# Last batch: normalisation tail split between VectorE and a ScalarE/GpSimd pair, with the order of the final stores

A Trainium2 kernel in raw Bass, reviewed for correctness before it was run.

## The reference

~~~python
import numpy as np
import jax
import jax.numpy as jnp
def _softmax(x, axis=-1):
    return jax.nn.softmax(x, axis=axis)
def _gelu(x):
    return jax.nn.gelu(x, approximate=True)
def _silu(x):
    return jax.nn.silu(x)
def _sigmoid(x):
    return jax.nn.sigmoid(x)
def _layernorm(x, axis=-1, eps=1e-05):
    m = jnp.mean(x, axis=axis, keepdims=True)
    v = jnp.var(x, axis=axis, keepdims=True)
    return (x - m) / jnp.sqrt(v + eps)
def _scatter_add(tgt, idx, src, axis=0):
    return tgt.at[idx].add(src)
def _segment_sum(src, seg, n):
    return jax.ops.segment_sum(src, seg, n)
kernel_name = 'mk_cond_seq_d1_seqx_r4_b5667f'
def setup_inputs(seed: int=0):
    np.random.seed(seed)
    _w = jnp.asarray
    def _rec_inputs():
        import jax
        import jax.numpy as jnp
        _rk = jax.random.key(seed)
        x = -1.528e-05 + 0.9999 * jax.random.normal(jax.random.fold_in(_rk, 1), (4, 512, 512), jnp.float32)
        _lenS = 512 - jax.random.randint(jax.random.fold_in(_rk, 7), (4,), 0, max(1, 512 // 4) + 1, jnp.int32)
        _lenS2 = 512 - jax.random.randint(jax.random.fold_in(_rk, 8), (4,), 0, max(1, 512 // 4) + 1, jnp.int32)
        itok_B_1_2 = jax.random.randint(jax.random.fold_in(_rk, 11), (4,), 1, 3, jnp.int32)
        return (x, itok_B_1_2)
    x, itok_B_1_2 = _rec_inputs()
    def _L0_cond_setup():
        import jax, jax.numpy as jnp
        import numpy as np
        B, S, H = (8, 512, 512)
        BN = 256
        E = 3
        LN_EPS = 1e-05
        key = jax.random.key(seed)
        ks = jax.random.split(key, 8)
        stream = jax.random.randint(ks[0], (B,), 0, E, dtype=jnp.int32)
        hidden_states = jax.random.normal(ks[1], (B, S, H), dtype=jnp.float32)
        W_down = jax.random.normal(ks[2], (E, H, BN), dtype=jnp.float32) * 0.02
        b_down = jnp.zeros((E, BN), dtype=jnp.float32)
        W_up = jax.random.normal(ks[3], (E, BN, H), dtype=jnp.float32) * 0.02
        b_up = jnp.zeros((E, H), dtype=jnp.float32)
        ln_w = jnp.ones((E, H), dtype=jnp.float32)
        ln_b = jnp.zeros((E, H), dtype=jnp.float32)
        return {'stream': stream, 'hidden_states': hidden_states, 'W_down': W_down, 'b_down': b_down, 'W_up': W_up, 'b_up': b_up, 'ln_w': ln_w, 'ln_b': ln_b}
    _L0_cond_all = _L0_cond_setup()
    _L0_cond_in = {k: v for k, v in _L0_cond_all.items() if k in ('W_down', 'b_down', 'W_up', 'b_up', 'ln_w', 'ln_b')}
    del _L0_cond_all
    return {'x': x, 'itok_B_1_2': itok_B_1_2, 'L0_cond_W_down': _L0_cond_in['W_down'], 'L0_cond_b_down': _L0_cond_in['b_down'], 'L0_cond_W_up': _L0_cond_in['W_up'], 'L0_cond_b_up': _L0_cond_in['b_up'], 'L0_cond_ln_w': _L0_cond_in['ln_w'], 'L0_cond_ln_b': _L0_cond_in['ln_b']}
def reference(x, itok_B_1_2, L0_cond_W_down, L0_cond_b_down, L0_cond_W_up, L0_cond_b_up, L0_cond_ln_w, L0_cond_ln_b):
    import jax
    import jax.numpy as jnp
    def _L0_cond_ref(stream, hidden_states, W_down, b_down, W_up, b_up, ln_w, ln_b):
        import jax, jax.numpy as jnp
        import numpy as np
        B, S, H = (8, 512, 512)
        BN = 256
        E = 3
        LN_EPS = 1e-05
        Wd = W_down[stream]
        bd = b_down[stream]
        Wu = W_up[stream]
        bu = b_up[stream]
        g = ln_w[stream]
        b = ln_b[stream]
        residual = hidden_states
        h = jnp.einsum('bsh,bhk->bsk', hidden_states, Wd) + bd[:, None, :]
        h = jax.nn.gelu(h, approximate=False)
        h = jnp.einsum('bsk,bkh->bsh', h, Wu) + bu[:, None, :]
        h = residual + h
        mean = jnp.mean(h, axis=-1, keepdims=True)
        var = jnp.mean(jnp.square(h - mean), axis=-1, keepdims=True)
        h = (h - mean) * jax.lax.rsqrt(var + LN_EPS)
        return h * g[:, None, :] + b[:, None, :]
    x = _L0_cond_ref(itok_B_1_2, x, L0_cond_W_down, L0_cond_b_down, L0_cond_W_up, L0_cond_b_up, L0_cond_ln_w, L0_cond_ln_b)
    return x
_drawn_inputs = setup_inputs
def setup_inputs(seed=0):
    import zlib
    import numpy as np
    out = dict(_drawn_inputs(seed))
    spreads = {'L0_cond_b_down': (0.0, 0.416),
     'L0_cond_b_up': (0.0, 0.1),
     'L0_cond_ln_w': (1.0, 0.2),
     'L0_cond_ln_b': (0.0, 0.1)}
    factors = {}
    for name, (base, spread) in spreads.items():
        noise = np.random.default_rng([zlib.crc32(name.encode()), seed]).standard_normal(out[name].shape)
        drawn = base * np.exp(spread * noise) if base else spread * noise
        out[name] = jnp.asarray(drawn.astype(out[name].dtype))
    for name, factor in factors.items():
        out[name] = (out[name] * factor).astype(out[name].dtype)
    return out
~~~

## The kernel before

This version passed the check below.

~~~python
from contextlib import ExitStack
import concourse.bass as bass
from concourse import mybir
F32 = mybir.dt.float32
F32R = mybir.dt.float32r
ACT = mybir.ActivationFunctionType
ALU = mybir.AluOpType
P = 128
WARM_UP_PRODUCTS = 12
EPS = 1e-5
DMA = 16
BIAS_PAD = 64
def conditional_adapter_kernel(
    nc: bass.Bass,
    x_cols: bass.AP,
    expert_of_batch: bass.AP,
    weights: bass.AP,
    ln_rows: bass.AP,
    out: bass.AP,
):
    B, _, KT, S = x_cols.shape
    H = KT * P
    BN = (weights.shape[2] - BIAS_PAD) // (2 * KT * P) * P
    JT = BN // P
    TT = S // P
    HALF = KT // 2
    BIAS0 = KT * BN
    WD_END = BIAS0 + 8
    WU0 = BIAS0 + BIAS_PAD
    WROW = WU0 + JT * H
    assert WROW == weights.shape[2] and JT + KT <= 8
    assert (B, KT, JT, TT) == (4, 4, 2, 4) and H <= 512 and S <= 512
    out_rows = out.rearrange("b (p t) h -> b p t h", t=TT)
    LAST = B - 1
    with ExitStack() as ctx:
        def sb(name, shape, dt=F32):
            return ctx.enter_context(nc.sbuf_tensor(name, shape, dt, align_bytes=64))
        def sem(name):
            return ctx.enter_context(nc.semaphore(name))
        x_raw = sb("x_raw", [P, B, KT, S])
        w_raw = sb("w_raw", [P, B, WROW])
        ln_gb = sb("ln_gb", [P, B, 2, H])
        x_res = sb("x_res", [P, 2, KT, S])
        x_hi = sb("x_hi", [P, 2, KT, S], F32R)
        x_lo = sb("x_lo", [P, 2, KT, S], F32R)
        wd_hi = sb("wd_hi", [P, 2, KT, BN], F32R)
        wd_lo = sb("wd_lo", [P, 2, KT, BN], F32R)
        wu_hi = sb("wu_hi", [P, 2, JT, H], F32R)
        wu_lo = sb("wu_lo", [P, 2, JT, H], F32R)
        hid_hi = sb("hid_hi", [P, 2, JT, S], F32R)
        hid_lo = sb("hid_lo", [P, 2, JT, S], F32R)
        result = sb("result", [P, 2, TT, H])
        stats = sb("stats", [P, 2, TT, 6])
        mean_var = sb("mean_var", [P, 2, TT, 2])
        var_eps = sb("var_eps", [P, 2, TT])
        rstd = sb("rstd", [P, 2, TT])
        minus_half = sb("minus_half", [P, TT])
        ident = sb("ident", [P, P])
        hid_ps = ctx.enter_context(nc.psum_tensor("hid_ps", [P, 2, JT, S], F32))
        y_ps = ctx.enter_context(nc.psum_tensor("y_ps", [P, TT, H], F32))
        def raw_wd(b, k0, k1):
            return w_raw[:, b, k0 * BN:k1 * BN].rearrange("q (k n) -> q k n", n=BN)
        def raw_wu(b, j0, j1):
            return w_raw[:, b, WU0 + j0 * H:WU0 + j1 * H].rearrange("q (j n) -> q j n", n=H)
        def bias_down(b, j):
            return w_raw[:, b, BIAS0 + j:BIAS0 + j + 1]
        def bias_up(b, k):
            return w_raw[:, b, BIAS0 + JT + k:BIAS0 + JT + k + 1]
        x_in = [[sem(f"x_in{b}{c}") for c in range(2)] for b in range(B)]
        first_wd_in = [sem(f"first_wd_in{c}") for c in range(2)]
        wd_in = [first_wd_in[1]] + [sem(f"wd_in{b}") for b in range(1, B)]
        wu_in = [sem(f"wu_in{b}") for b in range(B)]
        ln_in = [sem(f"ln_in{b}") for b in range(B)]
        stored = [[sem(f"stored{b}{c}") for c in range(2)] for b in range(LAST)]
        stored_last = [sem(f"stored_last{t}") for t in range(TT)]
        ident_zero = sem("ident_zero")
        ident_done = sem("ident_done")
        half_done = sem("half_done")
        first_wd_lo_done = sem("first_wd_lo_done")
        wd_lo_done = sem("wd_lo_done")
        wu_lo_done = sem("wu_lo_done")
        x_lo_done = sem("x_lo_done")
        rstd_done = sem("rstd_done")
        shifted = sem("shifted")
        first_wd_hi_done = sem("first_wd_hi_done")
        wd_hi_done = sem("wd_hi_done")
        wu_hi_done = sem("wu_hi_done")
        x_hi_done = sem("x_hi_done")
        x_res_done = sem("x_res_done")
        hid_hi_done = sem("hid_hi_done")
        hid_done = sem("hid_done")
        scaled = sem("scaled")
        early_x_hi_done = sem("early_x_hi_done")
        early_x_lo_done = sem("early_x_lo_done")
        hid_lo_done = sem("hid_lo_done")
        stats_done = sem("stats_done")
        mean_done = sem("mean_done")
        var_done = sem("var_done")
        centred = sem("centred")
        norm_done = sem("norm_done")
        last_norm_done = sem("last_norm_done")
        hid_ps_done = sem("hid_ps_done")
        res_placed = sem("res_placed")
        y_done = sem("y_done")
        EARLY = KT + HALF
        def psum_of_half(half):
            return LAST % 2 if half == 0 else 1 - LAST % 2
        def half_tokens(half):
            return slice(half * S // 2, (half + 1) * S // 2)
        SHARED_T = 1
        LAST_ON_DVE = [t for t in range(TT) if t != SHARED_T]
        block = ctx.enter_context(nc.Block())
        @block.sync
        def _(sp):
            expert = [sp.value_load(expert_of_batch[0:1, 0:1], min_val=0, max_val=weights.shape[0] - 1)]
            def row_of(b):
                return weights[bass.ds(expert[b], 1), :, :].rearrange("e q n -> (e q) n")
            def load_x(b, c):
                ks = slice(HALF * c, HALF * (c + 1))
                sp.dma_start(x_raw[:, b, ks, :], x_cols[b, :, ks, :]).then_inc(x_in[b][c], DMA)
            def load_wd(b):
                sp.dma_start(w_raw[:, b, 0:WD_END], row_of(b)[:, 0:WD_END]).then_inc(wd_in[b], DMA)
            def load_wu(b):
                sp.dma_start(w_raw[:, b, WU0:WROW], row_of(b)[:, WU0:WROW]).then_inc(wu_in[b], DMA)
            def load_ln(b):
                sp.dma_start(ln_gb[:, b, :, :].rearrange("q a h -> q (a h)"),
                             ln_rows[bass.ds(expert[b], 1), :].to_broadcast([P, 2 * H])).then_inc(ln_in[b], DMA)
            def store(b):
                for c in range(2):
                    ts = slice(2 * c, 2 * c + 2)
                    sp.wait_ge(norm_done, TT * b + 2 * c + 2)
                    sp.dma_start(out_rows[b, :, ts, :], result[:, b % 2, ts, :]).then_inc(stored[b][c], DMA)
            sp.dma_start(w_raw[:, 0, 0:HALF * BN], row_of(0)[:, 0:HALF * BN]).then_inc(first_wd_in[0], DMA)
            sp.dma_start(w_raw[:, 0, HALF * BN:WD_END], row_of(0)[:, HALF * BN:WD_END]).then_inc(first_wd_in[1], DMA)
            load_x(0, 1)
            load_wu(0)
            load_x(1, 0)
            load_x(1, 1)
            _, others = nc.values_load_multi_w_load_instructions(
                expert_of_batch[0:1, 1:B], engines=(mybir.EngineType.SP,), min_val=0, max_val=weights.shape[0] - 1)
            expert.extend(others)
            for b in range(1, B):
                if b > 1:
                    load_x(b, 0)
                    load_x(b, 1)
                load_wd(b)
                load_wu(b)
                load_ln(b - 1)
            load_ln(LAST)
            for b in range(LAST):
                store(b)
            for t in range(TT):
                if t == SHARED_T:
                    sp.wait_ge(shifted, 1)
                else:
                    sp.wait_ge(last_norm_done, LAST_ON_DVE.index(t) + 1)
                sp.dma_start(out_rows[LAST, :, t, :], result[:, LAST % 2, t, :]).then_inc(stored_last[t], DMA)
            for b in range(LAST):
                for c in range(2):
                    sp.wait_ge(stored[b][c], DMA)
            for t in range(TT):
                sp.wait_ge(stored_last[t], DMA)
        @block.gpsimd
        def _(pool):
            def lo_x(b, k):
                pool.wait_ge(x_hi_done, 2 * (b - 1) + k // HALF)
                nc.gpsimd.tensor_tensor(x_lo[:, b % 2, k, :], x_raw[:, b, k, :], x_hi[:, b % 2, k, :].bitcast(F32),
                                        ALU.subtract).then_inc(x_lo_done, 1)
            def lo_wd(b, c):
                pool.wait_ge(wd_hi_done, b)
                p, k0, k1 = b % 2, HALF * c, HALF * (c + 1)
                nc.gpsimd.tensor_tensor(wd_lo[:, p, k0:k1, :], raw_wd(b, k0, k1), wd_hi[:, p, k0:k1, :].bitcast(F32),
                                        ALU.subtract).then_inc(wd_lo_done, 1)
            def lo_wu(b, j):
                pool.wait_ge(wu_hi_done, b + 1)
                nc.gpsimd.tensor_tensor(wu_lo[:, b % 2, j, :], raw_wu(b, j, j + 1)[:, 0, :],
                                        wu_hi[:, b % 2, j, :].bitcast(F32), ALU.subtract).then_inc(wu_lo_done, 1)
            def inverse_std(b, t0, t1):
                pool.wait_ge(var_done, TT * b + t1)
                nc.gpsimd.tensor_tensor(rstd[:, b % 2, t0:t1], var_eps[:, b % 2, t0:t1], minus_half[:, t0:t1],
                                        ALU.pow).then_inc(rstd_done, t1 - t0)
            nc.gpsimd.memset(ident[:], 0.0).then_inc(ident_zero, 1)
            nc.gpsimd.memset(minus_half[:], -0.5).then_inc(half_done, 1)
            pool.wait_ge(ident_zero, 1)
            nc.gpsimd.affine_select(out=ident[:], in_=ident[:], compare_op=ALU.not_equal, fill=1.0, base=0,
                                    pattern=[[-1, P]], channel_multiplier=1).then_inc(ident_done, 1)
            pool.wait_ge(half_done, 1)
            pool.wait_ge(first_wd_hi_done, 1)
            nc.gpsimd.tensor_tensor(wd_lo[:, 0, :, P:BN], raw_wd(0, 0, KT)[:, :, P:BN],
                                    wd_hi[:, 0, :, P:BN].bitcast(F32), ALU.subtract).then_inc(first_wd_lo_done, 1)
            for b in range(B):
                for j in range(JT):
                    lo_wu(b, j)
                if b < LAST:
                    if b:
                        lo_x(b + 1, 0)
                        lo_x(b + 1, 1)
                    if b:
                        lo_wd(b + 1, 0)
                    lo_x(b + 1, 2)
                    lo_x(b + 1, 3)
                    if not b:
                        lo_wd(b + 1, 0)
                    lo_wd(b + 1, 1)
                    inverse_std(b, 0, 2)
                    inverse_std(b, 2, TT)
            for t in range(3):
                inverse_std(LAST, t, t + 1)
            pool.wait_ge(scaled, 1)
            nc.gpsimd.tensor_tensor(result[:, LAST % 2, SHARED_T, :], result[:, LAST % 2, SHARED_T, :],
                                    ln_gb[:, LAST, 1, :], ALU.add).then_inc(shifted, 1)
            inverse_std(LAST, 3, TT)
        @block.scalar
        def _(act):
            def hi_x(b, c):
                p, ks = b % 2, slice(HALF * c, HALF * (c + 1))
                act.wait_ge(x_in[b][c], DMA)
                if b >= 2 and c == 0:
                    act.wait_ge(hid_ps_done, JT * (b - 1))
                nc.scalar.activation(x_hi[:, p, ks, :], x_raw[:, b, ks, :], ACT.Copy).then_inc(x_hi_done, 1)
            def hi_wd(b):
                act.wait_ge(wd_in[b], DMA)
                nc.scalar.activation(wd_hi[:, b % 2, :, :], raw_wd(b, 0, KT), ACT.Copy).then_inc(wd_hi_done, 1)
            def hi_wu(b):
                act.wait_ge(wu_in[b], DMA)
                if b >= 2:
                    act.wait_ge(y_done, TT * (b - 1))
                nc.scalar.activation(wu_hi[:, b % 2, :, :], raw_wu(b, 0, JT), ACT.Copy).then_inc(wu_hi_done, 1)
            def residual(b):
                act.wait_ge(wd_in[b], DMA)
                if b >= 2:
                    act.wait_ge(res_placed, TT * (b - 1))
                for k in range(KT):
                    act.wait_ge(x_in[b][k // HALF], DMA)
                    nc.scalar.activation(x_res[:, b % 2, k, :], x_raw[:, b, k, :], ACT.Identity,
                                         bias=bias_up(b, k)).then_inc(x_res_done, 1)
            def gelu(b, j):
                p = b % 2
                act.wait_ge(hid_ps_done, JT * b + j + 1)
                nc.scalar.activation(hid_hi[:, p, j, :], hid_ps[:, p, j, :], ACT.Gelu,
                                     bias=bias_down(b, j)).then_inc(hid_hi_done, 1)
                nc.scalar.activation(hid_ps[:, p, j, :], hid_ps[:, p, j, :], ACT.Gelu,
                                     bias=bias_down(b, j)).then_inc(hid_done, 1)
            def gelu_half(half, j):
                p, q, tokens = LAST % 2, psum_of_half(half), half_tokens(half)
                act.wait_ge(hid_ps_done, JT * (LAST + half) + j + 1)
                nc.scalar.activation(hid_hi[:, p, j, tokens], hid_ps[:, q, j, 0:S // 2], ACT.Gelu,
                                     bias=bias_down(LAST, j)).then_inc(hid_hi_done, 1)
                nc.scalar.activation(hid_ps[:, q, j, 0:S // 2], hid_ps[:, q, j, 0:S // 2], ACT.Gelu,
                                     bias=bias_down(LAST, j)).then_inc(hid_done, 1)
            act.dma_start(x_raw[:, 0, 0:HALF, :], x_cols[0, :, 0:HALF, :]).then_inc(x_in[0][0], DMA)
            nc.scalar.preload_act_table(ACT.Gelu)
            for c in range(2):
                act.wait_ge(first_wd_in[c], DMA)
            nc.scalar.activation(wd_hi[:, 0, :, P:BN], raw_wd(0, 0, KT)[:, :, P:BN],
                                 ACT.Copy).then_inc(first_wd_hi_done, 1)
            residual(0)
            gelu(0, 0)
            hi_wu(0)
            gelu(0, 1)
            hi_x(1, 1)
            hi_wd(1)
            for b in range(1, B):
                hi_wu(b)
                residual(b)
                if b < LAST:
                    hi_x(b + 1, 0)
                    hi_wd(b + 1)
                    gelu(b, 0)
                    gelu(b, 1)
                    hi_x(b + 1, 1)
            for half in range(2):
                for j in range(JT):
                    gelu_half(half, j)
            act.wait_ge(rstd_done, TT * LAST + SHARED_T + 1)
            act.wait_ge(centred, TT * LAST + SHARED_T + 1)
            nc.scalar.activation(result[:, LAST % 2, SHARED_T, :], y_ps[:, SHARED_T, :], ACT.Copy,
                                 scale=rstd[:, LAST % 2, SHARED_T:SHARED_T + 1]).then_inc(scaled, 1)
        @block.vector
        def _(dve):
            def split_x(b, k):
                p, n = b % 2, KT * b + k + 1
                dve.wait_ge(x_in[b][k // HALF], DMA)
                nc.vector.tensor_copy(x_hi[:, p, k, :], x_raw[:, b, k, :]).then_inc(early_x_hi_done, 1)
                dve.wait_ge(early_x_hi_done, n)
                nc.vector.tensor_tensor(x_lo[:, p, k, :], x_raw[:, b, k, :], x_hi[:, p, k, :].bitcast(F32),
                                        ALU.subtract).then_inc(early_x_lo_done, 1)
            def lo_hidden(b, j):
                p = b % 2
                dve.wait_ge(hid_done, JT * b + j + 1)
                nc.vector.tensor_tensor(hid_lo[:, p, j, :], hid_ps[:, p, j, :], hid_hi[:, p, j, :].bitcast(F32),
                                        ALU.subtract).then_inc(hid_lo_done, 1)
            def lo_hidden_half(half, j):
                p, q, tokens = LAST % 2, psum_of_half(half), half_tokens(half)
                dve.wait_ge(hid_done, JT * (LAST + half) + j + 1)
                nc.vector.tensor_tensor(hid_lo[:, p, j, tokens], hid_ps[:, q, j, 0:S // 2],
                                        hid_hi[:, p, j, tokens].bitcast(F32), ALU.subtract).then_inc(hid_lo_done, 1)
            def tile_stats(b, t):
                dve.wait_ge(y_done, TT * b + t + 1)
                nc.vector.bn_stats(stats[:, b % 2, t, :], y_ps[:, t, :]).then_inc(stats_done, 1)
            def moments(b, t):
                dve.wait_ge(stats_done, TT * b + t + 1)
                nc.vector.bn_aggr(mean_var[:, b % 2, t, :], stats[:, b % 2, t, :]).then_inc(mean_done, 1)
            def shift_var(b, t0, t1):
                dve.wait_ge(mean_done, TT * b + t1)
                nc.vector.tensor_scalar(var_eps[:, b % 2, t0:t1], mean_var[:, b % 2, t0:t1, 1], EPS, None,
                                        ALU.add).then_inc(var_done, t1 - t0)
            def centre(b, t):
                p = b % 2
                dve.wait_ge(mean_done, TT * b + t + 1)
                if t == 0:
                    dve.wait_ge(ln_in[b], DMA)
                nc.vector.scalar_tensor_tensor(out=y_ps[:, t, :], in0=y_ps[:, t, :], scalar=mean_var[:, p, t, 0:1],
                                               in1=ln_gb[:, b, 0, :], op0=ALU.subtract,
                                               op1=ALU.mult).then_inc(centred, 1)
            def finish(b, t):
                p, n = b % 2, TT * b + t + 1
                dve.wait_ge(rstd_done, n)
                dve.wait_ge(centred, n)
                if b >= 2:
                    dve.wait_ge(stored[b - 2][t // 2], DMA)
                nc.vector.scalar_tensor_tensor(out=result[:, p, t, :], in0=y_ps[:, t, :], scalar=rstd[:, p, t:t + 1],
                                               in1=ln_gb[:, b, 1, :], op0=ALU.mult, op1=ALU.add).then_inc(
                                                   last_norm_done if b == LAST else norm_done, 1)
            for k in range(KT):
                split_x(0, k)
            split_x(1, 0)
            for j in range(JT):
                lo_hidden(0, j)
            split_x(1, 1)
            for b in range(LAST):
                for t in range(0, TT, 2):
                    tile_stats(b, t)
                    tile_stats(b, t + 1)
                    moments(b, t)
                    moments(b, t + 1)
                    shift_var(b, t, t + 2)
                    centre(b, t)
                    centre(b, t + 1)
                if b + 1 < LAST:
                    finish(b, 0)
                    finish(b, 1)
                    lo_hidden(b + 1, 0)
                    finish(b, 2)
                    finish(b, 3)
                    lo_hidden(b + 1, 1)
                else:
                    finish(b, 0)
                    lo_hidden_half(0, 0)
                    finish(b, 1)
                    lo_hidden_half(0, 1)
                    finish(b, 2)
                    lo_hidden_half(1, 0)
                    finish(b, 3)
            for t in range(TT):
                tile_stats(LAST, t)
                moments(LAST, t)
                shift_var(LAST, t, t + 1)
                centre(LAST, t)
                if t in LAST_ON_DVE:
                    finish(LAST, t)
                if t == 0:
                    lo_hidden_half(1, 1)
        @block.tensor
        def _(pe):
            def warm_up():
                pe.wait_ge(ident_done, 1)
                for _ in range(WARM_UP_PRODUCTS):
                    nc.tensor.matmul(y_ps[:, 0, 0:P], ident[:], ident[:], start=True, stop=True)
            def down_whole(j):
                for k in range(KT):
                    if k % HALF == 0:
                        pe.wait_ge(x_in[0][k // HALF], DMA)
                        pe.wait_ge(first_wd_in[k // HALF], DMA)
                    last = nc.tensor.matmul(hid_ps[:, 0, j, :], raw_wd(0, k, k + 1)[:, 0, j * P:(j + 1) * P],
                                            x_raw[:, 0, k, :], start=(k == 0), stop=(k == KT - 1))
                last.then_inc(hid_ps_done, 1)
            def x_hi_ready(b, k):
                if KT * b + k < EARLY:
                    pe.wait_ge(early_x_hi_done, KT * b + k + 1)
                else:
                    pe.wait_ge(x_hi_done, 2 * (b - 1) + k // HALF)
            def x_lo_ready(b, k):
                if KT * b + k < EARLY:
                    pe.wait_ge(early_x_lo_done, KT * b + k + 1)
                else:
                    pe.wait_ge(x_lo_done, KT * (b - 1) + k + 1 - HALF)
            def wd_hi_ready(b):
                if b == 0:
                    pe.wait_ge(first_wd_hi_done, 1)
                else:
                    pe.wait_ge(wd_hi_done, b)
            def wd_lo_ready(b, k):
                if b == 0:
                    pe.wait_ge(first_wd_lo_done, 1)
                else:
                    pe.wait_ge(wd_lo_done, 2 * (b - 1) + k // HALF + 1)
            def down(b, j, first):
                p = b % 2
                cols = slice(j * P, (j + 1) * P)
                for k in range(KT):
                    if first:
                        wd_hi_ready(b)
                        x_hi_ready(b, k)
                    nc.tensor.matmul(hid_ps[:, p, j, :], wd_hi[:, p, k, cols], x_hi[:, p, k, :],
                                     start=(k == 0), stop=False)
                    if first:
                        x_lo_ready(b, k)
                    nc.tensor.matmul(hid_ps[:, p, j, :], wd_hi[:, p, k, cols], x_lo[:, p, k, :],
                                     start=False, stop=False)
                    if first:
                        wd_lo_ready(b, k)
                    last = nc.tensor.matmul(hid_ps[:, p, j, :], wd_lo[:, p, k, cols], x_hi[:, p, k, :],
                                            start=False, stop=(k == KT - 1))
                last.then_inc(hid_ps_done, 1)
            def down_half(half, j):
                b, p, q = LAST, LAST % 2, psum_of_half(half)
                cols = slice(j * P, (j + 1) * P)
                tokens = half_tokens(half)
                for k in range(KT):
                    if (half, j) == (0, 0):
                        wd_hi_ready(b)
                        x_hi_ready(b, k)
                    nc.tensor.matmul(hid_ps[:, q, j, 0:S // 2], wd_hi[:, p, k, cols], x_hi[:, p, k, tokens],
                                     start=(k == 0), stop=False)
                    if (half, j) == (0, 0):
                        x_lo_ready(b, k)
                    nc.tensor.matmul(hid_ps[:, q, j, 0:S // 2], wd_hi[:, p, k, cols], x_lo[:, p, k, tokens],
                                     start=False, stop=False)
                    if (half, j) == (0, 0):
                        wd_lo_ready(b, k)
                    last = nc.tensor.matmul(hid_ps[:, q, j, 0:S // 2], wd_lo[:, p, k, cols], x_hi[:, p, k, tokens],
                                            start=False, stop=(k == KT - 1))
                last.then_inc(hid_ps_done, 1)
            def place_residual(b, t):
                pe.wait_ge(x_res_done, KT * (b + 1))
                if b:
                    pe.wait_ge(norm_done, TT * (b - 1) + t + 1)
                for k in range(KT):
                    last = nc.tensor.matmul(y_ps[:, t, k * P:(k + 1) * P], x_res[:, b % 2, k, t * P:(t + 1) * P],
                                            ident[:], start=(k == 0), stop=False, is_transpose=True,
                                            skip_group_check=True)
                last.then_inc(res_placed, 1)
            def up(b, t, j):
                p = b % 2
                rows = slice(t * P, (t + 1) * P)
                n = JT * b + j + 1
                if b == LAST and t >= 2:
                    n += JT
                if t == 0 or (t == 2 and b == LAST):
                    pe.wait_ge(hid_hi_done, n)
                    pe.wait_ge(wu_hi_done, b + 1)
                    pe.wait_ge(wu_lo_done, JT * b + j + 1)
                nc.tensor.matmul(y_ps[:, t, :], hid_hi[:, p, j, rows], wu_hi[:, p, j, :],
                                 start=False, stop=False, skip_group_check=True)
                nc.tensor.matmul(y_ps[:, t, :], hid_hi[:, p, j, rows], wu_lo[:, p, j, :],
                                 start=False, stop=False, skip_group_check=True)
                if t == 0 or (t == 2 and b == LAST):
                    pe.wait_ge(hid_lo_done, n)
                last = nc.tensor.matmul(y_ps[:, t, :], hid_lo[:, p, j, rows], wu_hi[:, p, j, :],
                                        start=False, stop=(j == JT - 1), skip_group_check=True)
                if j == JT - 1:
                    last.then_inc(y_done, 1)
            warm_up()
            for b in range(LAST):
                if b == 0:
                    down_whole(0)
                else:
                    down(b, 0, True)
                down(b, 1, b == 0)
                for t in range(TT if b == 0 else 2):
                    place_residual(b, t)
                for t, j in [(0, 0), (1, 0), (0, 1), (1, 1)]:
                    up(b, t, j)
                for t in range(2, TT):
                    if b:
                        place_residual(b, t)
                    for j in range(JT):
                        up(b, t, j)
            down_half(0, 0)
            down_half(0, 1)
            down_half(1, 0)
            place_residual(LAST, 0)
            place_residual(LAST, 1)
            up(LAST, 0, 0)
            up(LAST, 0, 1)
            down_half(1, 1)
            up(LAST, 1, 0)
            up(LAST, 1, 1)
            for t in range(2, TT):
                place_residual(LAST, t)
                for j in range(JT):
                    up(LAST, t, j)
def kernel(x, itok_B_1_2, L0_cond_W_down, L0_cond_b_down, L0_cond_W_up, L0_cond_b_up, L0_cond_ln_w, L0_cond_ln_b):
    import numpy as np
    import concourse.bacc as bacc
    from concourse.bass_utils import run_bass_kernel_spmd
    x = np.asarray(x)
    B, S, H = x.shape
    E, _, BN = L0_cond_W_down.shape
    kt, jt, tt = H // P, BN // P, S // P
    by_partition = lambda a, n: np.asarray(a).reshape(E, n, P, -1).transpose(0, 2, 1, 3).reshape(E, P, -1)
    biases = np.concatenate([by_partition(L0_cond_b_down, jt), by_partition(L0_cond_b_up, kt)], axis=2)
    arrays = {
        "x_cols": np.ascontiguousarray(x.reshape(B, P, tt, kt, P).transpose(0, 4, 3, 2, 1).reshape(B, P, kt, S)),
        "expert_of_batch": np.ascontiguousarray(np.asarray(itok_B_1_2).reshape(1, B)),
        "weights": np.concatenate([by_partition(L0_cond_W_down, kt),
                                   np.pad(biases, ((0, 0), (0, 0), (0, BIAS_PAD - jt - kt))),
                                   by_partition(L0_cond_W_up, jt)], axis=2),
        "ln_rows": np.concatenate([np.asarray(L0_cond_ln_w), np.asarray(L0_cond_ln_b)], axis=1),
    }
    nc = bacc.Bacc("TRN2", target_bir_lowering=False, num_devices=1)
    ins = [nc.dram_tensor(name, a.shape, mybir.dt.from_np(a.dtype), kind="ExternalInput").ap()
           for name, a in arrays.items()]
    out = nc.dram_tensor("out", (B, S, H), F32, kind="ExternalOutput").ap()
    conditional_adapter_kernel(nc, *ins, out)
    r = run_bass_kernel_spmd(nc, [arrays], core_ids=[0])
    return r.results[0]["out"]
~~~

## The change

The tail of the kernel is the last batch's four token tiles, each of which must be scaled by its inverse deviation, shifted and stored. The earlier version gave tile 1 to ScalarE (scale) and GpSimd (shift) to relieve VectorE. This version gives them tiles 1 and 2, so that VectorE can go straight from centring tile 2 to the statistics of tile 3. The GpSimd inverse deviations are interleaved with the shifts, and the final stores go out in the order 0, 1, 3, 2.

~~~diff
--- before.py
+++ after.py
@@ -106,10 +106,10 @@
         def psum_of_half(half):
             return LAST % 2 if half == 0 else 1 - LAST % 2
         def half_tokens(half):
             return slice(half * S // 2, (half + 1) * S // 2)
-        SHARED_T = 1
-        LAST_ON_DVE = [t for t in range(TT) if t != SHARED_T]
+        SHARED = [1, 2]
+        LAST_ON_DVE = [t for t in range(TT) if t not in SHARED]
         block = ctx.enter_context(nc.Block())
         @block.sync
         def _(sp):
             expert = [sp.value_load(expert_of_batch[0:1, 0:1], min_val=0, max_val=weights.shape[0] - 1)]
@@ -148,11 +148,11 @@
                 load_ln(b - 1)
             load_ln(LAST)
             for b in range(LAST):
                 store(b)
-            for t in range(TT):
-                if t == SHARED_T:
-                    sp.wait_ge(shifted, 1)
+            for t in [0, 1, 3, 2]:
+                if t in SHARED:
+                    sp.wait_ge(shifted, SHARED.index(t) + 1)
                 else:
                     sp.wait_ge(last_norm_done, LAST_ON_DVE.index(t) + 1)
                 sp.dma_start(out_rows[LAST, :, t, :], result[:, LAST % 2, t, :]).then_inc(stored_last[t], DMA)
             for b in range(LAST):
@@ -203,14 +203,18 @@
                         lo_wd(b + 1, 0)
                     lo_wd(b + 1, 1)
                     inverse_std(b, 0, 2)
                     inverse_std(b, 2, TT)
-            for t in range(3):
-                inverse_std(LAST, t, t + 1)
-            pool.wait_ge(scaled, 1)
-            nc.gpsimd.tensor_tensor(result[:, LAST % 2, SHARED_T, :], result[:, LAST % 2, SHARED_T, :],
-                                    ln_gb[:, LAST, 1, :], ALU.add).then_inc(shifted, 1)
+            def shift(t):
+                pool.wait_ge(scaled, SHARED.index(t) + 1)
+                nc.gpsimd.tensor_tensor(result[:, LAST % 2, t, :], result[:, LAST % 2, t, :],
+                                        ln_gb[:, LAST, 1, :], ALU.add).then_inc(shifted, 1)
+            inverse_std(LAST, 0, 1)
+            inverse_std(LAST, 1, 2)
+            shift(1)
+            inverse_std(LAST, 2, 3)
             inverse_std(LAST, 3, TT)
+            shift(2)
         @block.scalar
         def _(act):
             def hi_x(b, c):
                 p, ks = b % 2, slice(HALF * c, HALF * (c + 1))
@@ -271,12 +275,13 @@
                     hi_x(b + 1, 1)
             for half in range(2):
                 for j in range(JT):
                     gelu_half(half, j)
-            act.wait_ge(rstd_done, TT * LAST + SHARED_T + 1)
-            act.wait_ge(centred, TT * LAST + SHARED_T + 1)
-            nc.scalar.activation(result[:, LAST % 2, SHARED_T, :], y_ps[:, SHARED_T, :], ACT.Copy,
-                                 scale=rstd[:, LAST % 2, SHARED_T:SHARED_T + 1]).then_inc(scaled, 1)
+            for t in SHARED:
+                act.wait_ge(rstd_done, TT * LAST + t + 1)
+                act.wait_ge(centred, TT * LAST + t + 1)
+                nc.scalar.activation(result[:, LAST % 2, t, :], y_ps[:, t, :], ACT.Copy,
+                                     scale=rstd[:, LAST % 2, t:t + 1]).then_inc(scaled, 1)
         @block.vector
         def _(dve):
             def split_x(b, k):
                 p, n = b % 2, KT * b + k + 1
~~~

## The check

The check is the build for the chip, then a run in the instruction-level simulator with its race detector on. The run must end, and the outputs must be finite and agree with the reference within bounds. The ways it can end:

A. it passes
B. a data race: two accesses to the same memory (SBUF, PSUM or DRAM) that nothing orders, a PSUM bank conflict among them
C. a semaphore race: a wait that different increments can meet, or an increment or clear that is not ordered with a wait and can change what the wait sees
D. deadlock or hang: instructions wait on each other for ever, whether the build finds the cycle, the simulator stops, or the run times out
E. NaN or inf turns up in an output or on the way
F. wrong values: finite, but they differ from the reference by more than the check allows
G. a read of memory that was never written or still holds another tile's data, or an access out of bounds
H. the build refuses the kernel: no space, an operand or instruction that the hardware rules do not allow, or a check of the builder such as low-precision accumulation
I. the chip stops the program with an error

## The review, before the run

With B = 4, LAST = 3 and TT = 4, the last batch uses `result` slot 1. Batch 1 used that slot before it.

**Counts.**
- `last_norm_done`: LAST_ON_DVE is [0, 3], so the two increments meet waits 1 (t=0) and 2 (t=3).
- `scaled`: ACT increments it for tiles 1 and 2. Pool waits for 1 and 2.
- `shifted`: two Pool increments in order. SP waits for 1 (tile 1) and 2 (tile 2).
- `rstd_done`: Pool brings it to 13, 14, 15, 16. ACT waits for 14 and 15; DVE waits for 13 and 16.
- `centred`: DVE brings it to 13..16, and ACT waits for 14 and 15.

Each of these semaphores has one incrementing engine, so no wait can be met by a different increment.

**Deadlock.** `shift(1)` now stands before `inverse_std(LAST, 2, 3)`. It needs `scaled` 1, hence `rstd_done` 14 (already issued by Pool) and `centred` 14. DVE reaches centre(3,1) after finish(3,0), which of Pool's increments needs only `rstd_done` 13. `shift(2)` comes after both remaining inverses. There is no cycle.

**Data through the new path.**
- ACT reads `y_ps[:, 2, :]` after `centred` 15, and that bank is not written again. PE's work on tile 3 is in another bank.
- `rstd` column 2 is read after `rstd_done` 15.
- Pool reads `result` tile 2 after `scaled` 2 and writes it in place. SP stores it after `shifted` 2.
- `ln_gb[:, LAST, 1, :]` is ordered by DVE's `ln_in` wait in centre(3,0), which precedes `centred` 15.
- All four stores write disjoint rows, and SP waits for all of them at the end.

**Reuse of the result slot (least trusted place).** Batch 1's second store is issued after `norm_done` 8 and reads `result[:, 1, 2:4, :]`. It signals `stored[1][1]`. The next writer of tiles 2 and 3 in slot 1 must wait for that signal.

On DVE the guard is in `finish`: `dve.wait_ge(stored[b - 2][t // 2], DMA)`. The ACT path has no such line. It waits only for `rstd_done` and `centred`.

For tile 1 this was covered indirectly. finish(3,0) waits for `stored[1][0]`, and that semaphore covers tiles 0 and 1. centre(3,1) follows it in DVE order, so `centred` 14 carries the guarantee to ACT.

Tile 2 belongs to `stored[1][1]`. finish(3,2) would have waited for it but is no longer called. The only DVE wait for it left is in finish(3,3), and DVE's order is:

finish(3,0), lo_hidden_half(1,1), centre(3,1), centre(3,2) → `centred` 15, statistics and centre of tile 3, finish(3,3) → wait `stored[1][1]`.

ACT starts on `centred` 15, before that wait. `rstd_done` 15 comes from `var_done` 15, which is earlier still.

Other routes do not help. finish(2,t) waits for `stored[0]`. `norm_done` in `place_residual` leads back only to that. SP waits for `stored[1][1]` only after issuing every final store, and ACT waits for nothing that follows it. Issuing later DMAs on SP's queue does not prove that an earlier one finished, as the Trainium skill's DMA page says.

So ACT's write of `result[:, 1, 2, :]`, and Pool's in-place add after it, are unordered with the DMA read of the same bytes. In simulated time the store probably ended long before, so values would be right. A detector that follows semaphore ordering should still report the pair. The repair is an `act.wait_ge(stored[LAST - 2][t // 2], DMA)` before the activation.

**Numerics and build.** Tile 2 uses the same operations that tile 1 already passed with, at the same shapes and dtypes.

Chances: A 11%, B 83%, C 2%, D 1%, E 0.5%, F 1%, G 0.5%, H 0.5%, I 0.5%.

Forecast: B

## The result

The version failed with a data race.

~~~text
RaceCondition: Single-core race (core 0)
WRITE(result) without proper synchronization with prior op READ(result) that updates stored11 to 16, but this WRITE only waited on stored11 >= 0. The prior op is SDMA packets on HWDGE queue of SP (qSPDynamicHW) engines 0,1,2,3,4,5,6,7,8,9,10,11,12,13,14,15 (#23 on engine 0).
Prior Instruction I-174 :  SP DMACopy wait:S[norm_done]>=8 out=[dt.float32@out_set+263168:[[2048, 128], [1, 1024]]] in=[dt.float32@result_set+3072:[[4096, 128], [1, 1024]]] queue=qSPDynamicHW mode=Copy oob_is_err=True cce_op=AluOpType.bypass single_packet=False ant_dge_precooked=True  update:S[stored11]+=16
Current Instruction I-388 : ACT Activation wait:S[centred]>=15 out=[dt.float32@result_set+3072:[[4096, 128], [1, 512]]] in=[dt.float32@y_ps_set+1024:[[2048, 128], [1, 512]], 0, dt.float32@rstd_set+6:[[8, 128], [1, 1]], 0] func=ActivationFunctionType.Copy  update:S[scaled]++1
~~~

## The repair

A later version passed the same check. Against the failing version:

~~~diff
--- before.py
+++ after.py
@@ -279,6 +279,7 @@
             for t in SHARED:
                 act.wait_ge(rstd_done, TT * LAST + t + 1)
                 act.wait_ge(centred, TT * LAST + t + 1)
+                act.wait_ge(stored[LAST - 2][t // 2], DMA)
                 nc.scalar.activation(result[:, LAST % 2, t, :], y_ps[:, t, :], ACT.Copy,
                                      scale=rstd[:, LAST % 2, t:t + 1]).then_inc(scaled, 1)
         @block.vector
~~~

## Why

**The two accesses.** The message names a DMA read and an activation write of the same bytes, `result_set+3072`.

One partition of `result` holds 2 slots of 4 × 512 = 2048 elements, so 3072 = 2048 + 2 × 512 is slot 1, tile 2.

I-174 waits for `S[norm_done]>=8` and writes `out_set+263168`. In `store(b)` the wait is `TT * b + 2 * c + 2`, which is 8 for b=1, c=1. The output offset is 512 × 512 + 1024, which is batch 1 from tile 2 on. So I-174 is the second store of batch 1, and its completion adds 16 to `stored[1][1]`, printed as `stored11`.

I-388 waits for `S[centred]>=15`, which is `TT * LAST + t + 1` with LAST=3, t=2. It reads `y_ps_set+1024` (tile 2) and `rstd_set+6` (slot 1, column 2). So it is the second trip of `for t in SHARED:`, writing batch 3's tile 2 over batch 1's.

**What used to order them.** Before the change VectorE wrote tile 2 of the last batch in `finish(3, 2)`, where `dve.wait_ge(stored[b - 2][t // 2], DMA)` waits for `stored[1][1]`. `SHARED = [1, 2]` drops 2 from `LAST_ON_DVE`, so `finish(LAST, 2)` is no longer called. The ScalarE code that takes over the write carries over `rstd_done` and `centred` but not that wait.

**Why nothing else supplies it.** In VectorE's order `finish(3, 0)` comes first and waits for `stored[1][0]`. Then come `centre(3, 1)` (`centred` 14), `centre(3, 2)` (`centred` 15), the work on tile 3, and last `finish(3, 3)`, which waits for `stored[1][1]`. The increment that releases I-388 lies before the only VectorE wait that would have proved the store finished; SP's own wait for `stored[1][1]` comes after it has issued every final store. GpSimd's `rstd_done` 15 follows `var_done` 15, which VectorE issues earlier still, and `scaled` 1, which needs only `centred` 14 and `rstd_done` 14. Hence "this WRITE only waited on stored11 >= 0".

Tile 1 escaped in both versions: it falls under `stored[1][0]`, and `centred` 14 follows that wait on VectorE.

**The repair.** The one added line, `act.wait_ge(stored[LAST - 2][t // 2], DMA)`, stands before the activation.
- For t=2 it waits for `stored[1][1]` to reach 16, the store's whole increment. This is a cure: the write cannot start until the store is complete.
- It also covers GpSimd's in-place add on tile 2, which waits for `scaled` 2.
- For t=1 it waits for `stored[1][0]`, which the path through `centred` 14 already guaranteed.

It adds no cycle. SP issues both stores of batch 1 before any final store, and every `wait_ge` that SP meets up to them is on `norm_done`, for 8 at most. The repaired version passed the same check.

The store order `[0, 1, 3, 2]`, the `shift` helper and the interleaving of the inverse deviations are unchanged by the repair, so none of them had to be mended.

**Not settled.** Only one pair is printed, so whether the tool would also have reported the GpSimd add by itself is not shown. Nor is it shown whether the two accesses overlapped in simulated time, or whether the failing version's values were right.

## On a chip

The hazard is real on a chip, because no semaphore wait holds ScalarE back until the DMA engines have read batch 1's tile 2; a late store could send part of batch 3's scaled tile to batch 1's output, and nothing in the kernel would notice it. The Trainium skill's architecture overview calls unsynchronised concurrent access to the same memory a real hazard; how often the store would be that late, with a whole batch of work in between, was not run.

## The review in hindsight

The review forecast B and named the pair the tool printed: batch 1's second store and ScalarE's write of `result[:, 1, 2, :]`.

The deciding step was not to let tile 1's safety stand for tile 2. The earlier version had passed with a ScalarE path that had no `stored` wait. The review asked why, and found that `finish(3,0)` waits for `stored[1][0]` before `centre(3,1)`. It then applied `t // 2` to the new tile and got a different semaphore, whose remaining VectorE wait, in `finish(3,3)`, comes after `centred` 15. It also closed the other routes: `rstd_done`, `norm_done` and SP's final waits.

Its proposed wait is the line the repair added. Two small omissions, with no effect on the result: the count for `centred` lists ScalarE's waits only, although `finish` on VectorE also waits for 13 and 16; and `rstd_done` 15 is traced to `var_done` 15 only, although `shift(1)`, which stands before it on GpSimd, also waits for `scaled` 1.

## What to carry to other kernels

When a write moves from one engine to another, list every wait the old writer made before it, including the one that frees the buffer from an earlier store, and find each again on the new engine's path. If a sibling already works without an explicit wait, trace the chain that covers it and redo the index arithmetic for the new case: here `t // 2` sent tile 2 to another semaphore than tile 1. A wait on another engine helps only if it stands before an increment that the new writer waits for, directly or through a chain.
